# A change to a kernel

A Trainium2 kernel in raw Bass. Each change is traced through the code before it is run; then its result is given, and at the end why.

## The inputs

From the reference program:

~~~python
kernel_name = 'mk_lm_tower_d2_tok_ids512_r4_9d9d85'
~~~

The reference program's inputs, by name, type and shape:

~~~text
x: int32 [8, 256]
L0_tok_embed: float32 [8000, 128]
L0_tok_Wq: float32 [4, 128, 128]
L0_tok_bq: float32 [4, 128]
L0_tok_Wk: float32 [4, 128, 128]
L0_tok_bk: float32 [4, 128]
L0_tok_Wv: float32 [4, 128, 128]
L0_tok_bv: float32 [4, 128]
L0_tok_Wo: float32 [4, 128, 128]
L0_tok_bo: float32 [4, 128]
L0_tok_W1: float32 [4, 128, 512]
L0_tok_b1: float32 [4, 512]
L0_tok_W2: float32 [4, 512, 128]
L0_tok_b2: float32 [4, 128]
L0_tok_g1: float32 [4, 128]
L0_tok_be1: float32 [4, 128]
L0_tok_g2: float32 [4, 128]
L0_tok_be2: float32 [4, 128]
L0_tok_gf: float32 [128]
L0_tok_bf: float32 [128]
L0_attn_norm_gamma: float32 [128]
L0_attn_norm_beta: float32 [128]
L0_attn_w_qkv: float32 [128, 48]
L0_attn_w_out: float32 [16, 128]
L0_attn_b_out: float32 [128]
L0_attn_w_conv: float32 [1, 1, 33, 1]
L0_ffn_pin_w: float32 [256, 128]
L0_ffn_pin_b: float32 [128]
L0_ffn_router_w: float32 [128, 8]
L0_ffn_router_b: float32 [8]
L0_ffn_w1: float32 [8, 128, 512]
L0_ffn_b1: float32 [8, 512]
L0_ffn_w2: float32 [8, 512, 128]
L0_ffn_b2: float32 [8, 128]
L0_ffn_pout_w: float32 [128, 256]
L0_ffn_pout_b: float32 [256]
L0_ffn_ln_g: float32 [128]
L0_ffn_ln_b: float32 [128]
L1_attn_Wq: float32 [8, 128, 128]
L1_attn_bq: float32 [8, 128]
L1_attn_Wk: float32 [8, 128, 128]
L1_attn_bk: float32 [8, 128]
L1_attn_Wv: float32 [8, 128, 128]
L1_attn_bv: float32 [8, 128]
L1_attn_Wo: float32 [1024, 128]
L1_ffn_r_w1: float32 [128, 32]
L1_ffn_r_b1: float32 [32]
L1_ffn_r_w2: float32 [32, 3]
L1_ffn_r_b2: float32 [3]
L1_ffn_wq0: float32 [128, 128]
L1_ffn_wk0: float32 [128, 128]
L1_ffn_wv0: float32 [128, 128]
L1_ffn_wo0: float32 [128, 128]
L1_ffn_wq1: float32 [128, 128]
L1_ffn_wk1: float32 [128, 64]
L1_ffn_wv1: float32 [128, 64]
L1_ffn_wo1: float32 [128, 128]
L1_ffn_wq2: float32 [128, 128]
L1_ffn_wk2: float32 [128, 16]
L1_ffn_wv2: float32 [128, 16]
L1_ffn_wo2: float32 [128, 128]
~~~

## The kernel

This version passes the check below. Parts that the changes do not touch are left out, as marked.

~~~python
from contextlib import ExitStack
import concourse.bass as bass
from concourse import mybir
class Names:
    pass
F32 = mybir.dt.float32
BF16 = mybir.dt.bfloat16
I32 = mybir.dt.int32
ACT = mybir.ActivationFunctionType
ALU = mybir.AluOpType
AX = mybir.AxisListType
P = 128
B, S, D = 8, 256, 128
# ... lines 14 to 16 left out
PW = 2 * S
H, DK = 8, 16
# ... lines 19 to 26 left out
class Link:
    def __init__(self, eng, sem):
        self.eng, self.sem, self.n = eng, sem, 0
    def mark(self, ins):
        ins.then_inc(self.sem, 1)
        self.n += 1
        return self.n
    def wait(self, n=None):
        self.eng.wait_ge(self.sem, self.n if n is None else n)
    def step(self, ins):
        self.mark(ins)
        self.wait()
# ... lines 39 to 41 left out
        for key in uses(item):
# ... lines 43 to 93 left out
    kind, at = item[0], item[1]
# ... lines 95 to 98 left out
    if kind in ("V", "MT", "T1", "T2", "C1", "C2", "C4", "C5"):
        return [(kind, at)]
    return []
def emit_stages(nc, m, w, sem, ffn, order, out_dram=None):
# ... lines 103 to 106 left out
        kind = item[:2] if item[0] == "N" else item[0]
# ... lines 108 to 122 left out
        if key in turn:
            bank, n = turn[key]
            eng.wait_ge(sem["lin_ready"][bank], n + 1)
    def done(eng, name, key, each=1, more=0):
        if key in index:
            eng.wait_ge(sem[name], each * (index[key] + 1) - more)
    def read_out(key):
        kind, at = key[0], key[1]
# ... lines 131 to 138 left out
        if kind in ("C1", "C4") and ffn:
# ... lines 140 to 143 left out
        bank, n = turn[key]
        if n:
            eng.wait_ge(*read_out(at_turn[(bank, n - 1)]))
    with nc.Block() as block:
# ... lines 148 to 325 left out
        def _(act):
            chain = Link(act, sem["act_chain"])
            for item in order:
                kind, at = item[0], item[1]
                if kind == "A":
# ... lines 331 to 334 left out
                    for t, key in enumerate((("Aq", g), ("Ak", g))):
# ... lines 336 to 339 left out
                        bias = (m.bq4[:, 0:1] if t == 0 else w.bk) if ffn else 0.0
# ... lines 341 to 399 left out
            chain = Link(dve, sem["dve_chain"])
# ... lines 401 to 546 left out
def emit_norms(nc, m, sem, kinds, res=None, final=None, affine=None, turn=True):
# ... lines 548 to 555 left out
    with nc.Block() as block:
        @block.sync
        def _(sp):
            for dst, src in m.loads:
                sp.dma_start(dst, src).then_inc(sem["loaded"], 16)
            for dst, src in m.loads_ahead:
                sp.dma_start(dst, src).then_inc(sem["loaded_ahead"], 16)
            if m.loads_ahead:
                sp.wait_ge(sem["loaded_ahead"], 16 * len(m.loads_ahead))
        @block.vector
        def _(dve):
            chain = Link(dve, sem["dve_chain"])
            def finish(n):
# ... lines 569 to 574 left out
                T, R = group(m.T, g), group(m.R, g)
                dve.wait_ge(sem["loaded"], 16 * len(m.loads))
# ... lines 577 to 604 left out
            pool.wait_ge(sem["loaded"], 16 * len(m.loads))
# ... lines 606 to 621 left out
        def _(pe):
            for g in range(PAIRS if turn else 0):
                pe.wait_ge(sem["xhat_ready"], index[(last, g)] + 1)
                if g >= 2:
                    pe.wait_ge(sem["xT_ready"], g - 1)
                for i in range(4):
                    ins = pe.transpose(m.bank[g % 2][:, i * P:(i + 1) * P], group(dest[last], g)[:, i], m.ident[:, :])
                ins.then_inc(sem["lin_ready0"], 1)
        @block.scalar
        def _(act):
            act.wait_ge(sem["loaded"], 16 * len(m.loads))
# ... lines 633 to 662 left out
EXPERTS = 8
FREQ = S // 2 + 1
MT_ = B * P
MTOK = MT_ + B
MTILES = B + 1
# ... lines 668 to 686 left out
    bank, before, last, used = {}, {}, {}, {}
# ... lines 688 to 698 left out
        bank[item], before[item] = i, last.get(i)
        last[i], used[i] = item, n
    return bank, before
def token_mixer(nc, m, t, f, sem, settle, banks, stack):
    def sb(name, shape, dt=F32):
        return stack.enter_context(nc.sbuf_tensor(name, shape, dt))
    rows, cols, wqkv = sb("mx_rows", [P, 3, D]), sb("mx_cols", [P, 2]), sb("mx_wqkv", [P, 3 * DK])
    wqk = sb("mx_wqk", [P, KROW + DK])
    wout, wvT, vo = sb("mx_wout", [DK, D]), sb("mx_wvT", [DK, P]), sb("mx_vo", [P, D])
    T, X = sb("mx_T", [P, PAIRS, 4, D]), m.X
# ... lines 709 to 723 left out
    pv, w2 = sb("mx_pv", [P, PAIRS, D]), sb("mx_w2", [P, PAIRS, 2 * D])
# ... lines 725 to 727 left out
    place, before = mixer_places(order)
# ... lines 729 to 737 left out
        kind, g = key[0], key[-1]
# ... lines 739 to 749 left out
    with nc.Block() as block:
        @block.sync
        def _(sp):
            for dst, src in ((rows[:, :, :], t.attn_rows.broadcast_to([P, 3, D])), (cols[:, :], t.attn_cols)):
                sp.dma_start(dst, src).then_inc(sem["mix_rows_loaded"], 16)
            for dst, src in ((wqkv[:, :], t.all["L0_attn_w_qkv"]), (wout[:, :], t.all["L0_attn_w_out"])):
                sp.dma_start(dst, src).then_inc(sem["mix_w_loaded"], 16)
            sp.dma_start(toep[:, :, :], t.taps).then_inc(sem["mix_toep_loaded"], 16)
            sp.dma_start(fwd[:, :, :], t.all["fwd"]).then_inc(sem["mix_fwd_loaded"], 16)
            for dst, src in ((pin[:, :, :], t.all["L0_ffn_pin_w"].rearrange("(r p) n -> p r n", p=P)),
                             (pinb[:, :], t.all["L0_ffn_pin_b"].rearrange("(p a) -> p a", a=1)),
                             (f.rw[:, :], t.all["L0_ffn_router_w"])):
                sp.dma_start(dst, src).then_inc(sem["mix_pin_loaded"], 16)
            sp.wait_ge(sem["padded"], 1)
            for dst, src in f.loads + f.padded:
                sp.dma_start(dst, src).then_inc(sem["experts_ahead"], 16)
            sp.wait_ge(sem["experts_ahead"], 16 * len(f.loads + f.padded))
# ... lines 767 to 869 left out
                    product("B", hf, a, a).then_inc(sem["b_ready"], 1)
# ... lines 871 to 913 left out
        def _(act):
            act.wait_ge(sem["mix_rows_loaded"], 32)
            for item in order:
# ... lines 917 to 944 left out
                elif kind == "VW":
                    act.wait_ge(sem["vw_ready"], g + 1)
                    act.activation(flat(pairof(vw, g)), bank_of(item), ACT.Copy).then_inc(sem["vw_copied"], 1)
# ... lines 948 to 951 left out
                elif kind == "E31":
# ... lines 953 to 955 left out
                    for i in range(4):
                        ins = act.activation(e1[:, g, i // 2, i % 2, :], bank[:, S + i * LM:S + (i + 1) * LM], ACT.Exp,
                                             bias=nmax[:, g, 1 + i:2 + i], accum_out=sums[:, g, 2 + i:3 + i])
                    ins.then_inc(sem["exp31_ready"], 1)
                elif kind == "AT":
                    act.wait_ge(sem["a2_turned"], g + 1)
                    act.activation(a2T[:, g, :], bank_of(item)[:, 0:P], ACT.Copy).then_inc(sem["a2T_copied"], 1)
                elif kind == "ET":
# ... lines 964 to 967 left out
                    act.activation(e3T[:, g].rearrange("p k n -> p (k n)"), bank[:, 0:2 * P], ACT.Copy).then_inc(sem["e_copied"], 1)
                    act.activation(e1T[:, g].rearrange("p k n -> p (k n)"), bank[:, 2 * P:4 * P], ACT.Copy).then_inc(sem["e_copied"], 1)
# ... lines 970 to 982 left out
                elif kind == "B":
                    _, it, hf = item
                    act.wait_ge(sem["g_ready"], 2 * it + hf + 1)
                    act.activation(gg[:, half[hf], :], pinv_bank("G", hf), ACT.Copy).then_inc(sem["g_copied"], 1)
# ... lines 987 to 1006 left out
                elif kind == "HN":
                    act.wait_ge(sem["h_psum"], PAIRS + 1)
                    act.activation(f.hT[:, MT_:MTOK], bank_of(item)[:, 0:B], ACT.Identity, bias=pinb[:, 0:1]).then_inc(sem["hT_ready"], 1)
        @block.vector
        def _(dve):
            chain = Link(dve, sem["mix_dve"])
# ... lines 1013 to 1034 left out
                    dve.scalar_tensor_tensor(out=d[:, h, :], in0=pinv_bank("B", hf), scalar=-0.25, in1=a7[:, h, :], op0=ALU.mult, op1=ALU.add
                                             ).then_inc(sem["d_ready"], 1)
# ... lines 1037 to 1042 left out
            for item in order:
# ... lines 1044 to 1048 left out
                elif kind == "H":
# ... lines 1050 to 1053 left out
                    dve.tensor_tensor(pairof(m.R, g), T[:, g], bc4(rows[:, 1, :]), ALU.add).then_inc(sem["h_ready"], 1)
# ... lines 1055 to 1093 left out
                elif kind == "Z0":
# ... lines 1095 to 1098 left out
                    dve.reciprocal(allmax[:, 3:4], allmax[:, 2:3]).then_inc(sem["all_max"], 1)
# ... lines 1100 to 1102 left out
                    for src, dst in ((a2T, z), (a2, zT)):
                        dve.tensor_scalar(dst[:, :, :], src[:, :, :], allmax[:, 3:4], None, ALU.mult).then_inc(sem["scaled"], 1)
# ... lines 1105 to 1110 left out
                elif kind == "Y":
                    dve.wait_ge(sem["conv_added"], g + 1)
                    dve.wait_ge(sem["y_ready"], g + 1)
                    for i in range(4):
                        b2, qt = i // 2, i % 2
                        R = m.R[:, 4 * g + i, :]
                        ins = dve.scalar_tensor_tensor(out=R, in0=bank_of(item)[:, (2 * qt + b2) * P:(2 * qt + b2 + 1) * P],
                                                       scalar=sums[:, g, 2 + 2 * qt + b2:3 + 2 * qt + b2], in1=R, op0=ALU.mult, op1=ALU.add)
# ... lines 1119 to 1128 left out
        def _(pool):
            chain = Link(pool, sem["mix_pool"])
            for buf in (a2, w2):
                ins = pool.memset(buf[:, :, :], 0.0)
            ins.then_inc(sem["mix_consts"], 1)
            pool.memset(f.hT[:, MTOK:], 0.0)
# ... lines 1135 to 1138 left out
            for item in order:
# ... lines 1140 to 1149 left out
                elif kind == "N":
# ... lines 1151 to 1156 left out
                    pool.tensor_tensor(pairof(m.R, g), pairof(m.R, g), bc4(rows[:, 2, :]), ALU.add).then_inc(sem["bias_added"], 1)
                elif kind == "SC":
                    pool.wait_ge(sem["row_max"], 1)
                    pool.partition_all_reduce(allmax[:, 0:2], rowcol[:, 8:10], P, bass.bass_isa.ReduceOp.max).then_inc(sem["all_max"], 1)
                elif kind == "R":
                    pool.wait_ge(sem["r_stats"], g + 1)
                    chain.step(pool.tensor_tensor(frs[:, g, :], fve[:, g, :], half8[:, 0, :], ALU.pow))
                    pool.tensor_tensor(fnb[:, g, :], fnb[:, g, :], frs[:, g, :], ALU.mult).then_inc(sem["r_rstd"], 1)
                elif kind == "X":
                    pool.wait_ge(sem["x_ready"], g + 1)
# ... lines 1167 to 1173 stand in the diff
        return stack.enter_context(nc.sbuf_tensor(name, shape, dt))
    f = Names()
    f.hT, f.rw = sb("hT", [P, MTILES * P]), sb("rw", [P, EXPERTS])
    f.rb, f.b2 = sb("rb", [P, 2, EXPERTS]), sb("b2", [EXPERTS, P])
    f.w1, f.w2, f.b1 = sb("w1", [P, 2, 4 * P]), sb("w2", [P, 2, 4, P]), sb("b1", [P, 2, 4])
    f.inv, f.inv8 = sb("inv", [P, 2 * S]), sb("inv8", [P, B, S])
    f.pout, f.poutb, f.ramp = sb("pout", [P, 2, P]), sb("poutb", [P, P]), sb("ramp", [P, S])
    def up_weights(j, expert):
        return ((f.w1[:, j, :], t.all["L0_ffn_w1"][expert].rearrange("a p n -> (a p) n")),
                (f.b1[:, j, :], t.all["ffn_b1"][expert].rearrange("a p n -> (a p) n")))
    def w2_weights(j, expert):
        return f.w2[:, j], t.all["L0_ffn_w2"][expert].rearrange("a (c p) n -> p (a c) n", p=P)
    f.up_weights, f.w2_weights = up_weights, w2_weights
    f.loads = up_weights(0, slice(0, 1)) + (w2_weights(0, slice(0, 1)),) + up_weights(1, slice(1, 2)) + (
        (f.rb[:, :, :], t.all["router_rows"].broadcast_to([P, 2, EXPERTS])), (f.b2[:, :], t.all["L0_ffn_b2"]),
        (f.inv[:, :], t.all["inv"]), (f.pout[:, :, :], t.all["L0_ffn_pout_w"].rearrange("p (r n) -> p r n", r=2)))
    f.padded = ((f.inv8[0:B, :, :], t.all["inv8"]), (f.poutb[0:2, :], t.all["L0_ffn_pout_b"].rearrange("(r n) -> r n", r=2)),
# ... lines 1191 to 1202 stand in the diff
    inv, inv8, pout, poutb, ramp = f.inv, f.inv8, f.pout, f.poutb, f.ramp
# ... lines 1204 to 1227 stand in the diff
                        for r in range(2):
                            pe.matmul(o, yT[:, i % 2, r * S + kt * P:r * S + (kt + 1) * P], pout[:, r, :], start=(r == 0), stop=False)
                        ins = pe.matmul(o, ramp[:, kt * P:(kt + 1) * P], poutb[:, :], start=False, stop=True)
                    ins.then_inc(sem["ot_ready"], 1)
                elif kind == "TR":
                    pe.wait_ge(sem["xhat_ready"], i + 1)
                    if i >= 2:
                        pe.wait_ge(sem["xT_ready"], i - 1)
                    for k in range(4):
                        ins = pe.transpose(banks[:, 6 + i % 2, k * P:(k + 1) * P], m.T[:, 4 * i + k, :], m.ident[:, :])
# ... lines 1238 to 1243 stand in the diff
                    if i >= 2:
                        act.wait_ge(sem["ot_ready"], i - 1)
                    act.activation(yT[:, i % 2, :], banks[:, i % 2, :], ACT.Copy).then_inc(sem["irf_copied"], 1)
                elif kind == "XH":
                    act.wait_ge(sem["g_rstd"], i + 1)
                    for k in range(4):
                        ins = act.activation(m.X[:, 4 * i + k, :], banks[:, 2 + i, k * P:(k + 1) * P], ACT.Identity,
                                             scale=rs[:, 0, i, k:k + 1], bias=nb[:, 0, i, k:k + 1])
                    ins.then_inc(sem["ot_copied"], 1)
                elif kind == "T":
                    act.wait_ge(sem["rstd_ready"], i + 1)
                    for k in range(4):
                        ins = act.activation(m.T[:, 4 * i + k, :], m.R[:, 4 * i + k, :], ACT.Identity,
                                             scale=rs[:, 1, i, k:k + 1], bias=nb[:, 1, i, k:k + 1])
                    ins.then_inc(sem["xhat_ready"], 1)
                elif kind == "TR":
                    act.wait_ge(sem["lin_ready0"], i + 1)
# ... lines 1261 to 1267 stand in the diff
                chain.step(ins)
                for k in range(4):
                    ins = dve.bn_aggr(mv[:, n, i, k, :], stats[:, k, :])
# ... lines 1271 to 1273 left out
            for kind, i in order:
                if kind == "SG":
                    dve.wait_ge(sem["ot_ready"], 2 * i + 2)
                    statistics(0, i, lambda k: banks[:, 2 + i, k * P:(k + 1) * P]).then_inc(sem["g_stats"], 1)
                elif kind == "AF":
                    dve.wait_ge(sem["ot_copied"], i + 1)
                    dve.wait_ge(sem["bias_added"], i + 1)
                    chain.step(dve.tensor_tensor(pairof(m.X, i), pairof(m.X, i), bc4(gamma), ALU.mult))
                    chain.step(dve.tensor_tensor(pairof(m.R, i), pairof(m.R, i), pairof(m.X, i), ALU.add))
                    statistics(1, i, lambda k: m.R[:, 4 * i + k, :]).then_inc(sem["stats_ready"], 1)
        @block.gpsimd
        def _(pool):
            chain = Link(pool, sem["pool_chain"])
            pool.wait_ge(sem["loaded"], 16 * len(m.loads))
            for i in range(PAIRS):
                pool.tensor_tensor(pairof(m.R, i), pairof(m.R, i), bc4(beta), ALU.add).then_inc(sem["bias_added"], 1)
            for kind, i in order:
                if kind in ("SG", "AF"):
                    n = int(kind == "AF")
                    pool.wait_ge(sem["stats_ready"] if n else sem["g_stats"], i + 1)
# ... lines 1294 to 1456 stand in the diff
    s, f = np.arange(S)[:, None], np.arange(FREQ)[None, :]
    turn = 2 * np.pi * ((s * f) % S) / S
    fwd = np.concatenate([np.cos(turn), -np.sin(turn)], axis=1) / np.sqrt(S)
# ... lines 1460 to 1468 left out
WIDE_SEMS = ("heads_loaded vo_copied lin_ready0 lin_ready1 q_ready v_ready sc_ready max_ready "
             "exp_ready turned0 turned1 turned_dve turned_act av_ready added rows_ready dve_chain pool_chain act_chain").split()
# ... lines 1471 to 1478 left out
def wide_attention(nc, m, t, sem, settle, banks, stack, last_loads):
    def sb(name, shape, dt=F32):
        return stack.enter_context(nc.sbuf_tensor(name, shape, dt))
# ... lines 1482 to 1501 left out
        for _ in range(2):
# ... lines 1503 to 1509 left out
    def turn_of_heads(next_heads):
# ... lines 1511 to 1517 left out
        with nc.Block() as block:
            @block.sync
            def _(sp):
                if next_heads is not None:
                    for j in range(2):
                        sp.wait_ge(sem["q_ready"], 8 * (j + 1))
                        sp.wait_ge(sem["vo_copied"], 2 * j + 2)
                        for dst, src in head_loads(t, m, j, next_heads[j]):
                            sp.dma_start(dst, src).then_inc(sem["heads_loaded"], 16)
                    sp.wait_ge(sem["heads_loaded"], 16 * 2 * HEAD_LOADS)
                else:
                    for dst, src in last_loads:
                        sp.dma_start(dst, src).then_inc(sem["heads_loaded"], 16)
                    sp.wait_ge(sem["heads_loaded"], 16 * len(last_loads))
            @block.gpsimd
            def _(pool):
                if next_heads is None:
                    pool.memset(m.packed[MROW:MROW + 3, 1, :, :, :], 1.0)
# ... lines 1536 to 1597 left out
            def _(act):
                chain = Link(act, sem["act_chain"])
                for item in order:
                    if item[0] == "VO":
                        j = item[1]
                        act.activation(bv_wide[:, j, :], cols[:, j, 2:3].broadcast_to([P, D]), ACT.Copy).then_inc(sem["rows_ready"], 1)
                        chain.step(act.mul(qb[:, j:j + 1], cols[:, j, 0:1], scale))
                        ready(act, item)
                        act.activation(vo[:, j, :], lin[:, turn[item][0], 0:D], ACT.Copy).then_inc(sem["vo_copied"], 1)
                        act.activation(bvo[:, j, :], lin[:, turn[item][0], D:2 * D], ACT.Copy).then_inc(sem["vo_copied"], 1)
# ... lines 1608 to 1613 left out
                    elif item[0] == "SC":
# ... lines 1615 to 1620 left out
                        for qt in range(2):
                            ins = act.activation(probs[:, n % 3, qt, :], sc[:, n % 2, qt * S:(qt + 1) * S], ACT.Exp,
                                                 bias=nmax[:, n % 2, qt:qt + 1], accum_out=sums[:, n % 4, qt:qt + 1])
# ... lines 1624 to 1632 left out
            def _(dve):
                chain = Link(dve, sem["dve_chain"])
# ... lines 1635 to 1676 left out
def route_memory(nc, t, stack):
    r = Names()
    def sb(name, shape):
        return stack.enter_context(nc.sbuf_tensor(name, shape, F32))
    r.w1, r.b1, r.w2 = sb("r_w1", [P, RH]), sb("r_b1", [RH, 1]), sb("r_w2", [RH, OPTIONS])
    r.rows, r.wall = sb("r_rows", [P, 2, OPTIONS]), sb("wall", [P, OPTIONS, 4 * D])
    r.mean, r.r1 = sb("r_mean", [P, B]), sb("r1", [RH, B])
    r.lg, r.key, r.hot = sb("r_lg", [B, OPTIONS]), sb("r_key", [B, OPTIONS]), sb("r_hot", [B, OPTIONS])
    r.top, r.diag, r.ones = sb("r_top", [B, 2]), sb("r_diag", [B, B, OPTIONS]), sb("r_ones", [B, P])
    r.spread = sb("r_spread", [P, B, OPTIONS])
    r.loads = ((r.w1[:, :], t.all["L1_ffn_r_w1"]), (r.b1[:, :], t.all["L1_ffn_r_b1"].rearrange("(p a) -> p a", a=1)),
               (r.w2[:, :], t.all["L1_ffn_r_w2"]), (r.rows[:, :, :], t.all["route_rows"].broadcast_to([P, 2, OPTIONS])),
               (r.wall[:, :, :], t.all["gqa_w"]))
    return r
def choose_attention(nc, m, r, sem, banks):
    rb1, rw1, rw2, rows, mean, r1 = r.b1, r.w1, r.w2, r.rows, r.mean, r.r1
    lg, key, hot, top, diag, ones, spread = r.lg, r.key, r.hot, r.top, r.diag, r.ones, r.spread
# ... lines 1694 to 1714 left out
        def _(act):
            act.activation(m.v[:, :, :, DK + 1:SLOT], m.ident[:, 0:1].unsqueeze(2).unsqueeze(3).broadcast_to([P, TILES, H, SLOT - DK - 1]),
                           ACT.Copy, scale=0.0)
            act.activation(m.v[:, :, :, DK:DK + 1], m.ident[:, 0:1].unsqueeze(2).unsqueeze(3).broadcast_to([P, TILES, H, 1]),
                           ACT.Copy, scale=0.0, bias=1.0)
        @block.tensor
        def _(pe):
            pe.wait_ge(sem["mean_ready"], 1)
            pe.matmul(banks[0:RH, 0, 0:B], rw1[:, :], mean[:, :], start=True, stop=True).then_inc(sem["r1_ready"], 1)
            pe.wait_ge(sem["r1_copied"], 1)
            pe.matmul(banks[0:B, 1, 0:OPTIONS], r1[:, :], rw2[:, :], start=True, stop=True).then_inc(sem["r2_ready"], 1)
            pe.wait_ge(sem["hot_ready"], 1)
            pe.matmul(banks[:, 2, 0:B * OPTIONS], ones[:, :], diag[:, :, :].rearrange("p b o -> p (b o)"), start=True, stop=True
                      ).then_inc(sem["spread_ready"], 1)
def chosen_attention(nc, m, r, sem, out):
# ... lines 1730 to 1732 left out
    def choose(dve, chain, g):
        for o in range(OPTIONS):
            for b in (2 * g, 2 * g + 1):
                dst, scale = m.wsel[:, b].rearrange("p i n -> p (i n)"), r.spread[:, b, o:o + 1]
# ... lines 1737 to 1749 left out
def counters(nc, stack, names):
    made = [(n, stack.enter_context(nc.semaphore(n))) for n in names]
    first, last = made[0][1].num, made[-1][1].num
# ... lines 1753 to 1758 left out
def build(nc, t, out):
    with ExitStack() as stack:
        def sb(name, shape, dt=F32):
            return stack.enter_context(nc.sbuf_tensor(name, shape, dt))
        names = list(dict.fromkeys(LAYER_SEMS + NORM_SEMS + MIX_SEMS + MOE_SEMS + WIDE_SEMS + ROUTE_SEMS))
        s, all_sems = counters(nc, stack, names)
        sem = dict(s)
# ... lines 1766 to 1771 left out
        def settle():
            nc.all_engine_barrier(sems_to_clear=all_sems)
        m = Names()
        m.loads, m.loads_ahead = [], []
        m.ident, m.identb, m.mhalf = sb("ident", [P, P]), sb("identb", [P, P], BF16), sb("mhalf", [P, 4])
        m.R, m.xT = sb("R", [P, TILES, D]), sb("xT", [P, TOK])
        m.rows = sb("rows", [P, 3, D])
        banks = stack.enter_context(nc.psum_tensor("banks", [P, 8, PW], F32))
        m.norm_scratch = (sb("n_stats", [P, 4, 6]), sb("n_mv", [P, 3, 4, 2]), sb("n_vareps", [P, 3, 4]), sb("n_rstd", [P, 3, 4]),
                          sb("n_nmean", [P, 3, 4]))
        m.bank = [banks[:, 0, :], banks[:, 1, :]]
        sb("spare", [P, 56])
        with ExitStack() as small:
            tok_transformer(nc, m, t, sem, settle, banks, small)
        m.T, m.X = sb("T", [P, TILES, D]), sb("X", [P, TILES, D])
        m.loads = [(m.rows[:, 0:2, :], t.all["ffn_rows"].broadcast_to([P, 2, D]))]
# ... lines 1788 to 1797 left out
        route = route_memory(nc, t, stack)
# ... lines 1799 to 1802 left out
        m.loads, m.loads_ahead = [], []
        emit_norms(nc, m, sem, ("X",))
# ... lines 1805 to 1810 left out
def packed_memory(nc, stack, prefix):
    return stack.enter_context(nc.sbuf_tensor(prefix + "packed", [P, 2, PAIRS, H, PW], BF16))
def attention_memory(nc, m, banks, stack, prefix):
    def sb(name, shape, dt=F32):
        return stack.enter_context(nc.sbuf_tensor(prefix + name, shape, dt))
# ... lines 1816 to 1834 left out
LAYER_PAIRS = LAYERS * PAIRS
PERIOD = 26.631
PLACES = {
# ... lines 1838 to 1866 left out
def places_of(engine):
    rows = [(PERIOD * g + at, step, g) for step, at in PLACES[engine] for g in range(LAYER_PAIRS)]
    last = LAYER_PAIRS - PAIRS
    return [(step, g) for _, step, g in sorted(rows) if (g < last or step not in ("C5", "C5c")) and (g < PAIRS or step != "RB")]
def token_layers(nc, m, t, sem, banks, stack):
    def sb(name, shape, dt=F32):
        return stack.enter_context(nc.sbuf_tensor(name, shape, dt))
# ... lines 1874 to 1880 left out
    for step, g in order["pe"]:
        key = (step, g)
        if key[0] in LIN_STEPS:
# ... lines 1884 to 1898 left out
        if (step, g) in turn:
# ... lines 1900 to 1902 left out
        if step in ("Aq", "Ak"):
# ... lines 1904 to 1909 left out
        if step in ("C1", "C4"):
            return sem["sum_ready"], norm_at[(step, g)] + 1
        return sem[{"V": "v_ready", "C2": "x1T_ready", "C5": "xT_ready"}[step]], g + 1
    with nc.Block() as block:
# ... lines 1914 to 2077 left out
        def _(act):
            chain = Link(act, sem["act_chain"])
            for step, g in order["scalar"]:
                l, p = layer_of(g), g % PAIRS
                if step in ("fq", "pq", "fk", "pk"):
# ... lines 2083 to 2096 left out
                    act.activation(out, lin[turn[("Ak" if k else "Aq", g)][0]], ACT.Identity,
                                   bias=w.col(l, 1) if k else bq4[:, l % 2:l % 2 + 1], scale=1.0 if k else DK ** -0.5
# ... lines 2099 to 2148 left out
            chain = Link(dve, sem["dve_chain"])
# ... lines 2150 to 2278 left out
def tok_transformer(nc, m, t, sem, settle, banks, stack):
    def sb(name, shape, dt=F32):
        return stack.enter_context(nc.sbuf_tensor(name, shape, dt))
# ... lines 2282 to 2294 left out
    w.w1, w.w2 = (lambda l: wff1[:, l % 2, :]), (lambda l: wff2[:, l % 2])
# ... lines 2296 to 2298 left out
        one = slice(l, l + 1)
# ... lines 2300 to 2304 left out
    w.loads = loads_of
# ... lines 2306 to 2308 left out
        def _(sp):
            sp.dma_start(ids[:, :], t.ids).then_inc(sem["w_vec"], 16)
            sp.dma_start(m.ident[:, :], t.ident).then_inc(sem["w_proj"], 16)
            sp.dma_start(pe_sb[:, :, :], t.positions.rearrange("(i p) d -> p i d", p=P)).then_inc(sem["w_bc"], 16)
            n = 1
            sp.dma_start(bo_all[:, :, :], t.tok_rows[:, 1, :].unsqueeze(0).broadcast_to([P, LAYERS, D])).then_inc(sem["w_rest"], 16)
            for _, loads in w.loads(t, 0):
                for dst, src in loads:
                    sp.dma_start(dst, src).then_inc(sem["w_rest"], 16)
                    n += 1
            sp.wait_ge(sem["w_rest"], 16 * n)
        @block.vector
        def _(dve):
            chain = Link(dve, sem["dve_chain"])
# ... lines 2323 to 2328 left out
            dve.memset(m.v[:, :, :, DK:SLOT], 0.0).then_inc(sem["dve_chain"], 1)
# ... lines 2330 to 2344 left out
        def _(pool):
            pool.wait_ge(sem["q_ready"], 1)
            for i in range(TILES):
                pool.indirect_dma_start(m.R[:, i, :], None, t.embed,
                                        bass.IndirectOffsetOnAxis(ap=ids[:, i:i + 1], axis=0)
                                        ).then_inc(gathered[i // 4], 16)
        @block.tensor
        def _(pe):
            pe.wait_ge(sem["w_proj"], 16)
            for g in range(PAIRS):
                pe.wait_ge(sem["sum_ready"], g + 1)
                if g >= 2:
                    pe.wait_ge(sem["xT_ready"], g - 1)
                for i in range(4):
                    ins = pe.transpose(m.lin[g % 2][:, i * P:(i + 1) * P], m.R[:, 4 * g + i, :], m.ident[:, :])
                ins.then_inc(sem["lin_ready"][0], 1)
        @block.scalar
        def _(act):
            act.wait_ge(sem["w_proj"], 16)
            act.activation(m.packed[MROW:MROW + 3, 1, 0:2, :, :].rearrange("p a h n -> p (a h n)"),
                           m.ident[MROW:MROW + 3, 0:1].broadcast_to([3, 2 * H * PW]), ACT.Copy, scale=0.0, bias=1.0)
            for g in range(PAIRS):
                act.wait_ge(sem["lin_ready"][0], g + 1)
                act.activation(m.xT[:, g * PW:(g + 1) * PW], m.lin[g % 2], ACT.Copy).then_inc(sem["xT_ready"], 1)
# ... lines 2369 to 2410 left out
    wide = lambda a: a.reshape(D, -1, 1, DK).repeat(D // a.shape[1], axis=2).reshape(D, D)
# ... lines 2412 to 2418 left out
    t.ids, t.ident, t.positions, t.embed = aps["ids"], aps["ident"], aps["positions"], aps["L0_tok_embed"]
# ... lines 2420 to 2425 left out
~~~

## The check

Each version is built for the chip and then run in the instruction-level simulator with its race detector on. The run must end, and the outputs must be finite and agree with the reference within bounds. A version can fail by a data race, a semaphore race, a deadlock, NaN or inf, wrong values, a read of memory that it has not written, or a refusal by the build. The simulator fills memory that was never written with NaN and refuses most reads of bytes that still belong to an earlier tile. The race detector takes semaphore waits and drains, with what follows from them, as order. Queue order serves between TensorE's matmuls and transposes, except in the row-tile case below; on another engine it does not order a compute instruction's write after an earlier compute instruction's read, whatever the distance. It also counts as data races, when nothing orders them, two engines on one PSUM bank and 32-partition quadrant, reads included; two matmuls from different row tiles of one tiling mode into one bank and quadrant; and two Pool instructions in which different Q7 cores both read or both write the same 16 partitions, the cores being counted from each operand's start partition. A wait on an engine's compute instruction covers its earlier compute instructions. Most reads of SBUF or PSUM bytes last written under another tensor's name are refused, padding included.

## Change 1, to the kernel above

~~~diff
--- before.py
+++ after.py
@@ -1167,7 +1167,7 @@
                     pool.tensor_tensor(pairof(m.R, g), pairof(m.R, g), pairof(X, g), ALU.add)
     settle()
 MOE_SEMS = ("logits_ready chosen weights_exp gates_ready gates_turned gates_copied "
-            "bias_ready bias_added_moe experts_loaded w2_odd up_ready hid_ready down_ready down_added irf_ready irf_copied ot_ready ot_copied g_stats g_rstd "
+            "bias_ready bias_added_moe up_loaded w2_loaded up_ready hid_ready down_ready down_added irf_ready irf_copied ot_ready ot_copied g_stats g_rstd "
             "dve_chain pool_chain act_chain").split()
 def expert_memory(nc, t, stack):
     def sb(name, shape, dt=F32):
@@ -1191,12 +1191,20 @@
                 (f.ramp[0:2, :], t.all["ramp"]))
     return f
 def back_order():
-    return [("IR", 0), ("IR", 1), ("OP", 0), ("IR", 2), ("OP", 1), ("SG", 0), ("IR", 3), ("OP", 2), ("XH", 0), ("IR", 4), ("OP", 3), ("SG", 1),
+    return [("DN", 0), ("DN", 1), ("IR", 0), ("DN", 2), ("IR", 1), ("OP", 0), ("IR", 2), ("OP", 1), ("SG", 0), ("IR", 3), ("OP", 2), ("XH", 0), ("IR", 4), ("OP", 3), ("SG", 1),
             ("IR", 5), ("OP", 4), ("AF", 0), ("XH", 1), ("IR", 6), ("OP", 5), ("SG", 2), ("T", 0), ("IR", 7), ("OP", 6), ("AF", 1), ("XH", 2),
             ("OP", 7), ("TR", 0), ("SG", 3), ("T", 1), ("AF", 2), ("XH", 3), ("TR", 1), ("T", 2), ("AF", 3), ("TR", 2), ("T", 3), ("TR", 3)]
-def back_to_tokens(nc, m, f, sem, banks, acc, stack):
+def frequency_experts(nc, m, t, f, sem, settle, banks, stack):
     def sb(name, shape, dt=F32):
         return stack.enter_context(nc.sbuf_tensor(name, shape, dt))
+    hT, rw, rb, b2, w1, w2, b1 = f.hT, f.rw, f.rb, f.b2, f.w1, f.w2, f.b1
+    lg, oh1, oh2, key = (sb(n, [P, MTILES, EXPERTS]) for n in ("lg", "oh1", "oh2", "key"))
+    gates = sb("gates", [P, EXPERTS, MTILES])
+    top = sb("top", [P, 6, MTILES])
+    gT = sb("gT", [EXPERTS, MTILES * P])
+    acc = sb("acc", [P, MTILES, D])
+    hid = sb("hid", [P, 2, 4, MTOK])
+    spare = ((0, 4, 7), (4, 4, 6), (8, 1, 5))
     yT = sb("yT", [P, 2, 2 * S])
     stats, mv, ve = sb("bk_stats", [P, 4, 6]), sb("bk_mv", [P, 2, PAIRS, 4, 2]), sb("bk_ve", [P, 2, PAIRS, 4])
     rs, nb = sb("bk_rs", [P, 2, PAIRS, 4]), sb("bk_nb", [P, 2, PAIRS, 4])
@@ -1204,24 +1212,142 @@
     order = back_order()
     pairof = lambda buf, g: buf[:, 4 * g:4 * g + 4, :]
     gamma, beta = m.rows[:, 0, :], m.rows[:, 1, :]
+    def tiles_down(e, part):
+        tiles = list(range(MTILES)) if e < EXPERTS - 1 else [B] + list(range(B))
+        return tiles[4 * part:4 * part + 4]
+    def last_added(b):
+        return 3 * (EXPERTS - 1) + (b + 1) // 4 + 1
+    def one(e):
+        return slice(e, e + 1)
+    def route(dve):
+        chain = Link(dve, sem["dve_chain"])
+        wide = lambda x: x.unsqueeze(2).broadcast_to([P, MTILES, EXPERTS])
+        every = lambda x: x.unsqueeze(1).broadcast_to([P, MTILES, EXPERTS])
+        dve.wait_ge(sem["logits_ready"], 1)
+        chain.step(dve.tensor_tensor(lg[:, :, :], banks[:, 6, 0:MTILES * EXPERTS].rearrange("p (i e) -> p i e", e=EXPERTS),
+                                     every(rb[:, 0, :]), ALU.add))
+        for k, oh in enumerate((oh1, oh2)):
+            chain.step(dve.tensor_reduce(top[:, k, :], lg[:, :, :], AX.X, ALU.max))
+            chain.step(dve.tensor_tensor(key[:, :, :], lg[:, :, :], wide(top[:, k, :]), ALU.is_equal))
+            chain.step(dve.tensor_tensor(key[:, :, :], key[:, :, :], every(rb[:, 1, :]), ALU.mult))
+            chain.step(dve.tensor_reduce(top[:, 3, :], key[:, :, :], AX.X, ALU.max))
+            chain.step(dve.tensor_tensor(oh[:, :, :], key[:, :, :], wide(top[:, 3, :]), ALU.is_equal))
+            if k == 0:
+                chain.step(dve.scalar_tensor_tensor(out=lg[:, :, :], in0=oh[:, :, :], scalar=-3.0e38, in1=lg[:, :, :],
+                                                    op0=ALU.mult, op1=ALU.add))
+        dve.tensor_tensor(top[:, 2, :], top[:, 1, :], top[:, 0, :], ALU.subtract).then_inc(sem["chosen"], 1)
+        dve.wait_ge(sem["weights_exp"], 1)
+        chain.step(dve.tensor_scalar(top[:, 4, :], top[:, 2, :], 1.0, None, ALU.add))
+        chain.step(dve.reciprocal(top[:, 4, :], top[:, 4, :]))
+        chain.step(dve.tensor_tensor(top[:, 5, :], top[:, 2, :], top[:, 4, :], ALU.mult))
+        chain.step(dve.tensor_tensor(oh1[:, :, :], oh1[:, :, :], wide(top[:, 4, :]), ALU.mult))
+        chain.step(dve.tensor_tensor(oh2[:, :, :], oh2[:, :, :], wide(top[:, 5, :]), ALU.mult))
+        dve.tensor_tensor(gates[:, :, :].rearrange("p e i -> p i e"), oh1[:, :, :], oh2[:, :, :], ALU.add
+                          ).then_inc(sem["gates_ready"], 1)
+        for n, (i0, cn, bank) in enumerate(spare):
+            dve.wait_ge(sem["bias_ready"], n + 1)
+            dve.tensor_copy(acc[:, i0:i0 + cn, :].rearrange("p i d -> p (i d)"), banks[:, bank, 0:cn * P]
+                            ).then_inc(sem["bias_added_moe"], 1)
+        dve.wait_ge(sem["bias_added_moe"], len(spare))
+        return chain
     with nc.Block() as block:
         @block.sync
         def _(sp):
+            def up_load(e):
+                if e >= 2:
+                    sp.wait_ge(sem["hid_ready"], 9 * (e - 1))
+                if e >= 3:
+                    sp.wait_ge(sem["up_loaded"], 32 * (e - 2))
+                for dst, src in f.up_weights(e % 2, one(e)):
+                    sp.dma_start(dst, src).then_inc(sem["up_loaded"], 16)
+            def w2_load(e):
+                if e >= 2:
+                    sp.wait_ge(sem["down_ready"], 3 * (e - 1))
+                    sp.wait_ge(sem["w2_loaded"], 16 * (e - 1))
+                sp.dma_start(*f.w2_weights(e % 2, one(e))).then_inc(sem["w2_loaded"], 16)
+            w2_load(1)
+            up_load(2)
+            for e in range(2, EXPERTS):
+                if e + 1 < EXPERTS:
+                    up_load(e + 1)
+                w2_load(e)
             for dst, src in m.loads:
                 sp.dma_start(dst, src).then_inc(sem["loaded"], 16)
             for dst, src in m.loads_ahead:
                 sp.dma_start(dst, src).then_inc(sem["loaded_ahead"], 16)
+            sp.wait_ge(sem["up_loaded"], 32 * (EXPERTS - 2))
+            sp.wait_ge(sem["w2_loaded"], 16 * (EXPERTS - 1))
+            sp.wait_ge(sem["loaded"], 16 * len(m.loads))
             sp.wait_ge(sem["loaded_ahead"], 16 * len(m.loads_ahead))
         @block.tensor
         def _(pe):
+            def up(e):
+                j = e % 2
+                if e >= 2:
+                    pe.wait_ge(sem["up_loaded"], 32 * (e - 1))
+                for c in range(4):
+                    for k in range(2):
+                        n = 9 * e + 2 * c + k
+                        if n >= 4:
+                            pe.wait_ge(sem["hid_ready"], n - 3)
+                        pe.matmul(banks[:, n % 4, :], w1[:, j, c * P:(c + 1) * P], hT[:, k * PW:(k + 1) * PW],
+                                  start=True, stop=True).then_inc(sem["up_ready"], 1)
+                n = 9 * e + 8
+                pe.wait_ge(sem["hid_ready"], n - 3)
+                for c in range(4):
+                    ins = pe.matmul(banks[:, n % 4, c * B:(c + 1) * B], w1[:, j, c * P:(c + 1) * P],
+                                    hT[:, MT_:MTOK], start=True, stop=True)
+                ins.then_inc(sem["up_ready"], 1)
+            def down(e, part):
+                j, n = e % 2, 3 * e + part
+                if part == 0:
+                    pe.wait_ge(sem["hid_ready"], 9 * (e + 1))
+                    if e:
+                        pe.wait_ge(sem["w2_loaded"], 16 * e)
+                if n >= 2:
+                    pe.wait_ge(sem["down_added"], n - 1)
+                for k, i in enumerate(tiles_down(e, part)):
+                    rows = P if i < B else B
+                    for c in range(4):
+                        ins = pe.matmul(banks[0:rows, 4 + n % 2, k * P:(k + 1) * P], hid[:, j, c, i * P:i * P + rows], w2[:, j, c, :],
+                                        start=(c == 0), stop=(c == 3))
+                ins.then_inc(sem["down_ready"], 1)
+            for i in range(MTILES):
+                ins = pe.matmul(banks[:, 6, i * EXPERTS:(i + 1) * EXPERTS], hT[:, i * P:(i + 1) * P], rw[:, :],
+                                start=True, stop=True)
+            ins.then_inc(sem["logits_ready"], 1)
+            up(0)
+            pe.wait_ge(sem["gates_ready"], 1)
+            for i0, cn, bank in spare:
+                for i in range(cn):
+                    ins = pe.transpose(banks[0:EXPERTS, bank, i * P:(i + 1) * P], gates[:, :, i0 + i], m.ident[:, :])
+                ins.then_inc(sem["gates_turned"], 1)
+            up(1)
+            for n, (i0, cn, bank) in enumerate(spare):
+                pe.wait_ge(sem["gates_copied"], n + 1)
+                for i in range(cn):
+                    c = (i0 + i) * P
+                    ins = pe.matmul(banks[:, bank, i * P:(i + 1) * P], gT[:, c:c + P], b2[:, :], start=True, stop=True)
+                ins.then_inc(sem["bias_ready"], 1)
+            pe.wait_ge(sem["bias_added_moe"], len(spare))
+            for e in range(EXPERTS - 1):
+                for part in range(3):
+                    down(e, part)
+                if e + 2 < EXPERTS:
+                    up(e + 2)
             for kind, i in order:
-                if kind == "IR":
+                if kind == "DN":
+                    down(EXPERTS - 1, i)
+                elif kind == "IR":
                     if i >= 2:
                         pe.wait_ge(sem["irf_copied"], i - 1)
+                    pe.wait_ge(sem["down_added"], last_added(i))
                     pe.matmul(banks[:, i % 2, :], acc[:, i, :], inv[:, :], start=True, stop=False)
                     pe.matmul(banks[:, i % 2, 0:S], acc[:, B, :], inv8[:, i, :], start=False, stop=True).then_inc(sem["irf_ready"], 1)
                 elif kind == "OP":
                     pe.wait_ge(sem["irf_copied"], i + 1)
+                    if i == 0:
+                        pe.wait_ge(sem["down_added"], 3 * EXPERTS)
                     for kt in range(2):
                         c = ((i % 2) * 2 + kt) * P
                         o = banks[:, 2 + i // 2, c:c + P]
@@ -1238,6 +1364,31 @@
                     ins.then_inc(sem["lin_ready0"], 1)
         @block.scalar
         def _(act):
+            for e in range(EXPERTS):
+                j = e % 2
+                if e >= 2:
+                    act.wait_ge(sem["up_loaded"], 32 * (e - 1))
+                    act.wait_ge(sem["down_ready"], 3 * (e - 1))
+                for c in range(4):
+                    for k in range(2):
+                        n = 9 * e + 2 * c + k
+                        if n == 5:
+                            act.wait_ge(sem["chosen"], 1)
+                            act.activation(top[:, 2, :], top[:, 2, :], ACT.Exp).then_inc(sem["weights_exp"], 1)
+                        if n == 11:
+                            for i, (i0, cn, bank) in enumerate(spare):
+                                act.wait_ge(sem["gates_turned"], i + 1)
+                                act.activation(gT[:, i0 * P:(i0 + cn) * P], banks[0:EXPERTS, bank, 0:cn * P], ACT.Copy
+                                               ).then_inc(sem["gates_copied"], 1)
+                        act.wait_ge(sem["up_ready"], n + 1)
+                        act.activation(hid[:, j, c, k * PW:(k + 1) * PW], banks[:, n % 4, :], ACT.Gelu,
+                                       bias=b1[:, j, c:c + 1]).then_inc(sem["hid_ready"], 1)
+                n = 9 * e + 8
+                act.wait_ge(sem["up_ready"], n + 1)
+                for c in range(4):
+                    ins = act.activation(hid[:, j, c, MT_:MTOK], banks[:, n % 4, c * B:(c + 1) * B], ACT.Gelu,
+                                         bias=b1[:, j, c:c + 1])
+                ins.then_inc(sem["hid_ready"], 1)
             for kind, i in order:
                 if kind == "IR":
                     act.wait_ge(sem["irf_ready"], i + 1)
@@ -1261,7 +1412,19 @@
                     act.activation(m.xT[:, i * PW:(i + 1) * PW], banks[:, 6 + i % 2, :], ACT.Copy).then_inc(sem["xT_ready"], 1)
         @block.vector
         def _(dve):
-            chain = Link(dve, sem["dve_chain"])
+            chain = route(dve)
+            for e in range(EXPERTS):
+                for part in range(3):
+                    n = 3 * e + part
+                    dve.wait_ge(sem["down_ready"], n + 1)
+                    if e:
+                        dve.wait_ge(sem["down_added"], n - 2)
+                    for k, i in enumerate(tiles_down(e, part)):
+                        rows = P if i < B else B
+                        a = acc[0:rows, i, :]
+                        ins = dve.scalar_tensor_tensor(out=a, in0=banks[0:rows, 4 + n % 2, k * P:(k + 1) * P],
+                                                       scalar=gates[0:rows, e, i:i + 1], in1=a, op0=ALU.mult, op1=ALU.add)
+                    ins.then_inc(sem["down_added"], 1)
             def statistics(n, i, source):
                 for k in range(4):
                     ins = dve.bn_stats(stats[:, k, :], source(k))
@@ -1294,163 +1457,6 @@
                     chain.step(pool.tensor_tensor(rs[:, n, i, :], ve[:, n, i, :], m.mhalf[:, :], ALU.pow))
                     pool.tensor_tensor(nb[:, n, i, :], nb[:, n, i, :], rs[:, n, i, :], ALU.mult
                                        ).then_inc(sem["rstd_ready"] if n else sem["g_rstd"], 1)
-def frequency_experts(nc, m, t, f, sem, settle, banks, stack):
-    def sb(name, shape, dt=F32):
-        return stack.enter_context(nc.sbuf_tensor(name, shape, dt))
-    hT, rw, rb, b2, w1, w2, b1 = f.hT, f.rw, f.rb, f.b2, f.w1, f.w2, f.b1
-    up_weights, w2_weights = f.up_weights, f.w2_weights
-    lg, oh1, oh2, key = (sb(n, [P, MTILES, EXPERTS]) for n in ("lg", "oh1", "oh2", "key"))
-    gates = sb("gates", [P, EXPERTS, MTILES])
-    top = sb("top", [P, 6, MTILES])
-    gT = sb("gT", [EXPERTS, MTILES * P])
-    acc = sb("acc", [P, MTILES, D])
-    hid = sb("hid", [P, 2, 4, MTOK])
-    spare = ((0, 4, 7), (4, 4, 6), (8, 1, 5))
-    def one(expert):
-        return bass.ds(expert, 1)
-    def route(dve):
-        chain = Link(dve, sem["dve_chain"])
-        wide = lambda x: x.unsqueeze(2).broadcast_to([P, MTILES, EXPERTS])
-        every = lambda x: x.unsqueeze(1).broadcast_to([P, MTILES, EXPERTS])
-        dve.wait_ge(sem["logits_ready"], 1)
-        chain.step(dve.tensor_tensor(lg[:, :, :], banks[:, 6, 0:MTILES * EXPERTS].rearrange("p (i e) -> p i e", e=EXPERTS),
-                                     every(rb[:, 0, :]), ALU.add))
-        for k, oh in enumerate((oh1, oh2)):
-            chain.step(dve.tensor_reduce(top[:, k, :], lg[:, :, :], AX.X, ALU.max))
-            chain.step(dve.tensor_tensor(key[:, :, :], lg[:, :, :], wide(top[:, k, :]), ALU.is_equal))
-            chain.step(dve.tensor_tensor(key[:, :, :], key[:, :, :], every(rb[:, 1, :]), ALU.mult))
-            chain.step(dve.tensor_reduce(top[:, 3, :], key[:, :, :], AX.X, ALU.max))
-            chain.step(dve.tensor_tensor(oh[:, :, :], key[:, :, :], wide(top[:, 3, :]), ALU.is_equal))
-            if k == 0:
-                chain.step(dve.scalar_tensor_tensor(out=lg[:, :, :], in0=oh[:, :, :], scalar=-3.0e38, in1=lg[:, :, :],
-                                                    op0=ALU.mult, op1=ALU.add))
-        dve.tensor_tensor(top[:, 2, :], top[:, 1, :], top[:, 0, :], ALU.subtract).then_inc(sem["chosen"], 1)
-        dve.wait_ge(sem["weights_exp"], 1)
-        chain.step(dve.tensor_scalar(top[:, 4, :], top[:, 2, :], 1.0, None, ALU.add))
-        chain.step(dve.reciprocal(top[:, 4, :], top[:, 4, :]))
-        chain.step(dve.tensor_tensor(top[:, 5, :], top[:, 2, :], top[:, 4, :], ALU.mult))
-        chain.step(dve.tensor_tensor(oh1[:, :, :], oh1[:, :, :], wide(top[:, 4, :]), ALU.mult))
-        chain.step(dve.tensor_tensor(oh2[:, :, :], oh2[:, :, :], wide(top[:, 5, :]), ALU.mult))
-        dve.tensor_tensor(gates[:, :, :].rearrange("p e i -> p i e"), oh1[:, :, :], oh2[:, :, :], ALU.add
-                          ).then_inc(sem["gates_ready"], 1)
-        for n, (i0, cn, bank) in enumerate(spare):
-            dve.wait_ge(sem["bias_ready"], n + 1)
-            dve.tensor_copy(acc[:, i0:i0 + cn, :].rearrange("p i d -> p (i d)"), banks[:, bank, 0:cn * P]
-                            ).then_inc(sem["bias_added_moe"], 1)
-        dve.wait_ge(sem["bias_added_moe"], len(spare))
-    def turn_of_experts(even, odd, ahead, first=False):
-        with nc.Block() as block:
-            @block.sync
-            def _(sp):
-                sp.dma_start(*w2_weights(1, one(odd))).then_inc(sem["w2_odd"], 16)
-                if ahead is not None:
-                    for j in range(2):
-                        sp.wait_ge(sem["hid_ready"], 9 * (j + 1))
-                        for dst, src in up_weights(j, one(ahead[j])):
-                            sp.dma_start(dst, src).then_inc(sem["experts_loaded"], 16)
-                    sp.wait_ge(sem["down_ready"], 3)
-                    sp.dma_start(*w2_weights(0, one(ahead[0]))).then_inc(sem["experts_loaded"], 16)
-                    sp.wait_ge(sem["experts_loaded"], 16 * 5)
-                sp.wait_ge(sem["w2_odd"], 16)
-            @block.tensor
-            def _(pe):
-                def up(j):
-                    for c in range(4):
-                        for k in range(2):
-                            n = 9 * j + 2 * c + k
-                            if n >= 4:
-                                pe.wait_ge(sem["hid_ready"], n - 3)
-                            pe.matmul(banks[:, n % 4, :], w1[:, j, c * P:(c + 1) * P], hT[:, k * PW:(k + 1) * PW],
-                                      start=True, stop=True).then_inc(sem["up_ready"], 1)
-                    n = 9 * j + 8
-                    pe.wait_ge(sem["hid_ready"], n - 3)
-                    for c in range(4):
-                        ins = pe.matmul(banks[:, n % 4, c * B:(c + 1) * B], w1[:, j, c * P:(c + 1) * P],
-                                        hT[:, MT_:MTOK], start=True, stop=True)
-                    ins.then_inc(sem["up_ready"], 1)
-                def down(j):
-                    pe.wait_ge(sem["hid_ready"], 9 * (j + 1))
-                    for i in range(MTILES):
-                        n = 3 * j + i // 4
-                        if i % 4 == 0 and n >= 2:
-                            pe.wait_ge(sem["down_added"], n - 1)
-                        rows = P if i < B else B
-                        out = banks[0:rows, 4 + n % 2, (i % 4) * P:(i % 4 + 1) * P]
-                        for c in range(4):
-                            ins = pe.matmul(out, hid[:, j, c, i * P:i * P + rows], w2[:, j, c, :], start=(c == 0), stop=(c == 3))
-                        if i % 4 == 3 or i == B:
-                            ins.then_inc(sem["down_ready"], 1)
-                if first:
-                    for i in range(MTILES):
-                        ins = pe.matmul(banks[:, 6, i * EXPERTS:(i + 1) * EXPERTS], hT[:, i * P:(i + 1) * P], rw[:, :],
-                                        start=True, stop=True)
-                    ins.then_inc(sem["logits_ready"], 1)
-                up(0)
-                if first:
-                    pe.wait_ge(sem["gates_ready"], 1)
-                    for i0, cn, bank in spare:
-                        for i in range(cn):
-                            ins = pe.transpose(banks[0:EXPERTS, bank, i * P:(i + 1) * P], gates[:, :, i0 + i], m.ident[:, :])
-                        ins.then_inc(sem["gates_turned"], 1)
-                up(1)
-                if first:
-                    for n, (i0, cn, bank) in enumerate(spare):
-                        pe.wait_ge(sem["gates_copied"], n + 1)
-                        for i in range(cn):
-                            c = (i0 + i) * P
-                            ins = pe.matmul(banks[:, bank, i * P:(i + 1) * P], gT[:, c:c + P], b2[:, :], start=True, stop=True)
-                        ins.then_inc(sem["bias_ready"], 1)
-                    pe.wait_ge(sem["bias_added_moe"], len(spare))
-                down(0)
-                pe.wait_ge(sem["w2_odd"], 16)
-                down(1)
-            @block.scalar
-            def _(act):
-                for j in range(2):
-                    for c in range(4):
-                        for k in range(2):
-                            n = 9 * j + 2 * c + k
-                            if first and n == 5:
-                                act.wait_ge(sem["chosen"], 1)
-                                act.activation(top[:, 2, :], top[:, 2, :], ACT.Exp).then_inc(sem["weights_exp"], 1)
-                            if first and n == 11:
-                                for i, (i0, cn, bank) in enumerate(spare):
-                                    act.wait_ge(sem["gates_turned"], i + 1)
-                                    act.activation(gT[:, i0 * P:(i0 + cn) * P], banks[0:EXPERTS, bank, 0:cn * P], ACT.Copy
-                                                   ).then_inc(sem["gates_copied"], 1)
-                            act.wait_ge(sem["up_ready"], n + 1)
-                            act.activation(hid[:, j, c, k * PW:(k + 1) * PW], banks[:, n % 4, :], ACT.Gelu,
-                                           bias=b1[:, j, c:c + 1]).then_inc(sem["hid_ready"], 1)
-                    n = 9 * j + 8
-                    act.wait_ge(sem["up_ready"], n + 1)
-                    for c in range(4):
-                        ins = act.activation(hid[:, j, c, MT_:MTOK], banks[:, n % 4, c * B:(c + 1) * B], ACT.Gelu,
-                                             bias=b1[:, j, c:c + 1])
-                    ins.then_inc(sem["hid_ready"], 1)
-            @block.vector
-            def _(dve):
-                if first:
-                    route(dve)
-                for j in range(2):
-                    for i in range(MTILES):
-                        n = 3 * j + i // 4
-                        if i % 4 == 0:
-                            dve.wait_ge(sem["down_ready"], n + 1)
-                            if j:
-                                dve.wait_ge(sem["down_added"], n - 2)
-                        rows = P if i < B else B
-                        a = acc[0:rows, i, :]
-                        ins = dve.scalar_tensor_tensor(out=a, in0=banks[0:rows, 4 + n % 2, (i % 4) * P:(i % 4 + 1) * P],
-                                                       scalar=gates[0:rows, one((even, odd)[j]), i], in1=a,
-                                                       op0=ALU.mult, op1=ALU.add)
-                        if i % 4 == 3 or i == B:
-                            ins.then_inc(sem["down_added"], 1)
-        settle()
-    turn_of_experts(0, 1, (2, 3), first=True)
-    with nc.Fori(1, EXPERTS // 2 - 1) as pair:
-        turn_of_experts(2 * pair, 2 * pair + 1, (2 * pair + 2, 2 * pair + 3))
-    turn_of_experts(EXPERTS - 2, EXPERTS - 1, None)
-    back_to_tokens(nc, m, f, sem, banks, acc, stack)
     settle()
 def moe_constants():
     import numpy as np
~~~

### Trace

1. Hunks in order.
- `MOE_SEMS`: `experts_loaded` and `w2_odd` go; `up_loaded` and `w2_loaded` come.
- `back_order`: adds `("DN", 0..2)`. `frequency_experts` takes over the body of `back_to_tokens`, with buffers `acc`, `hid`, `gates`, `yT`. `tiles_down` and `last_added` are new, and `route` returns its `chain`.
- Sync: `up_load` for experts 2 to 7 and `w2_load` for experts 1 to 7, then `m.loads`, `m.loads_ahead`.
- TensorE: `up` on banks 0-3, `down` on banks 4-5, spares on 5-7, then the back half on banks 0-7.
- ScalarE: one loop over 8 experts. VectorE: 24 groups of `acc` updates, then the statistics.
- The `Fori`, three kinds of expert block and the settles between them are removed.

2. Up weights. Is `w1[:, j]` overwritten while in use? `up_load(2)` waits `hid_ready` 9 and writes slot 0. Expert 0's ninth increment comes after ScalarE met `up_ready` 9, so TensorE and ScalarE have both finished with `w1`/`b1` slot 0. `up_load(3)` waits `hid_ready` 18 and `up_loaded` 32. `up_load(7)` waits `hid_ready` 54 (expert 5 done) and `up_loaded` 160. Each pair of DMAs has fully landed before the next pair is issued, so the Trainium skill's warning in "DMA: Bandwidth & Descriptors" about two DMAs in flight on one semaphore does not bite across experts. The consumers wait `32 * (e - 1)`: 32 for expert 2, 192 for expert 7. The six loaded experts give 192, which the final sync wait also names.

3. Down weights. `w2_load(1)` has no wait, and slot 1 is not in `f.loads`. `w2_load(2)` waits `down_ready` 3 and `w2_loaded` 16. `w2_load(7)` waits `down_ready` 18, which is expert 5's last group, and `w2_loaded` 96. `down(e)` waits `16 * e`: 16, 32, ..., 112. These agree with seven loads, one outstanding at a time.

4. Can the order hang? TensorE runs up0, up1, down0, up2, down1, up3, and so on. Sync runs w2(1), up(2), up(3), w2(2), up(4), w2(3). up3 needs 64 on `up_loaded`; `up_load(3)` needs `hid_ready` 18, from up1. down2 needs w2(2), which needs `down_ready` 3 from down0. `up_load(4)` needs `hid_ready` 27, from up2, which precedes down1, up3 and down2 on TensorE. ScalarE at expert 2 waits `down_ready` 3, met before up2. At e = 7, w2(7) needs `down_ready` 18 from down5, ahead of down6 and down7. No cycle appears.

5. Banks 0-3. Matmul n writes bank `n % 4` after `hid_ready` n - 3, which says the read of n - 4 is finished. The counter runs 0 to 71: at n = 9, bank 1 waits 6 and n = 5 was its last use. At n = 71, bank 3 waits 68. `hid[:, j]` at expert 2 is rewritten only after `down_ready` 3, and at expert 7 after 18. All close.

6. Spares. The logits use bank 6; the gate transposes start after `gates_ready`. Down matmuls on banks 4 and 5 start after `bias_added_moe` 3, so bank 5's bias copy has been read. Group n of down waits `down_added` n - 1, freeing bank `4 + n % 2` from group n - 2. For n = 21 that wait is 20, for n = 23 it is 22.

7. VectorE on `acc`. The guard is
`if e: dve.wait_ge(sem["down_added"], n - 2)`,
meaning groups 0 to n - 3 are complete. For experts 0 to 6, part p always covers the same tiles, so the previous writer of a tile is group n - 3. At n = 3, tiles 0-3 were last written by group 0 and the wait is 1. At n = 20, tile 8 was last written by group 17 and the wait is 18. Those close.

8. Expert 7 has another order: `[B] + list(range(B))` is 8, 0, 1, ..., 7. Its parts are [8, 0, 1, 2], [3, 4, 5, 6] and [7]. Does the same distance hold?
- n = 22, tiles 3-6: tile 3's last writer is group 18, tiles 4-6's is 19. The wait is 20, groups 0-19. Closed.
- n = 23, tile 7: last writer group 19, wait 21. Closed.
- n = 21, tiles 0-2: last writer group 18, wait 19. Closed.
- n = 21, tile 8: last writer is expert 6 part 2, group 20. The wait of 19 covers groups 0-18 only.

9. Might another wait cover group 20, which needs `down_added` 21? VectorE at n = 21 waits `down_ready` 22. TensorE's group 21 waited `hid_ready` 72, `w2_loaded` 112 and `down_added` 20. The 20 covers groups up to 19. ScalarE's 72nd increment depends on `down_ready` 18 and `up_ready` 72; sync's w2(7) depends on `down_ready` 18 and `w2_loaded` 96. None carries 21. Group 20 is one instruction, writing `acc[0:8, 8, :]`; the next VectorE instruction has `in1=a` on exactly those bytes and writes them back. Nothing but VectorE queue order stands between them. The Trainium skill's "VectorE: DVE Perf Modes" says that the DRAIN does not make a same-engine read-after-write safe, and that AWS's compiler treats one as needing a semaphore. It is a read after write and a write after write that no semaphore orders.

10. Back half. `last_added(0)` = 22, `last_added(3)` = 23, `last_added(7)` = 24; they match the parts of step 8. IR 0 overwrites bank 0, last used by n = 68, after `hid_ready` 72. OP 0 waits `down_added` 24 before banks 2-5, and its start on bank 2 follows the same `hid_ready`. TR uses banks 6 and 7, freed by `bias_added_moe`. DN items are skipped by the other engines, since their branches test other kinds.

11. Chain and pool. The returned `chain` keeps counting on `dve_chain`, so later steps wait for larger values. Pool waits `loaded`, issued after w2(7), and no wait on the way there needs Pool, so lateness does not hang. The targets of `m.loads_ahead` are on left-out lines and carry no verdict. `gates[0:rows, e, i:i + 1]` is a plain `[rows, 1]` scalar operand, legal on VectorE.

12. Weighing. Loads, banks and counts close. The single fault is tile 8 at group 21: the rotated order shortens the rewrite distance from three groups to one while the wait stays at n - 2. The missing edge is absent on every schedule, so the detector should report it as a data race on `acc` before any output comparison.

Verdict before the run: it fails with a data race (chance of passing: 5 in 100).

### Result

The version failed with a data race.

~~~text
RaceCondition: Single-core race (core 0)
READ(acc) without proper synchronization with prior op WRITE(acc) which is DVE instruction #1324, but this READ is only synchronized with DVE instructions through #1323.
Prior Instruction I-10676 : DVE TensorScalarPtr wait:S[down_added]>=18 out=[dt.float32@acc_set+1024:[[1152, 8], [1, 128]]] in=[dt.float32@banks_set+2048:[[4096, 8], [1, 128]], dt.float32@gates_set+62:[[72, 8], [1, 1]], dt.float32@acc_set+1024:[[1152, 8], [1, 128]]] op0=AluOpType.mult reverse0=False op1=AluOpType.add reverse1=False apply_transpose=False is_tensor_scalar_addr=False is_scalar_tensor_tensor=True is_tensor_tensor_scan=False negate_second_output=False  update:S[down_added]++1
Current Instruction I-10679 : DVE TensorScalarPtr wait:S[down_added]>=19 out=[dt.float32@acc_set+1024:[[1152, 8], [1, 128]]] in=[dt.float32@banks_set+2560:[[4096, 8], [1, 128]], dt.float32@gates_set+71:[[72, 8], [1, 1]], dt.float32@acc_set+1024:[[1152, 8], [1, 128]]] op0=AluOpType.mult reverse0=False op1=AluOpType.add reverse1=False apply_transpose=False is_tensor_scalar_addr=False is_scalar_tensor_tensor=True is_tensor_tensor_scan=False negate_second_output=False 
~~~

## Trying a fix

Steps 8 and 9 found this fault. Prior instruction #1324, with wait 18, is group 20; the current one, with wait 19, is group 21 on `acc[0:8, 8, :]`. Coverage ends at #1323, so group 21 needs `down_added` 21. Groups 22 and 23 are already covered.

~~~diff
--- before.py
+++ after.py
@@ -1419,5 +1419,5 @@
                     dve.wait_ge(sem["down_ready"], n + 1)
                     if e:
-                        dve.wait_ge(sem["down_added"], n - 2)
+                        dve.wait_ge(sem["down_added"], n if e == EXPERTS - 1 and part == 0 else n - 2)
                     for k, i in enumerate(tiles_down(e, part)):
                         rows = P if i < B else B
~~~

Group 21 now waits for `down_added` 21, which group 20's only instruction supplies, so tile 8's read and write follow that write. All 21 counted increments stand earlier in VectorE's order, hence no deadlock and no new count. Every other group keeps its wait, and the rotated order stays. The remaining risk is a hidden fault in the merged block, such as a target of `m.loads_ahead` on left-out lines; the printed waits on banks and weights recount cleanly. Chance of passing: 89 in 100.

The patched version passed the check.

The run confirms that `down_added` 21 at group 21 removes the race and that no second fault shows in the check; the patched version was not run on a chip. The patch cures the fault. It gives up the slack between groups 20 and 21 on VectorE, which the data needs given up, and keeps the rotated order and the merged block.

## Why change 1 failed

The rule, from the check's text, is that VectorE's queue order alone does not order a read after an earlier write; a semaphore wait or a drain has to cover that write. Before the change, each expert took the tiles in the same order, so within a block a tile's last writer was always three groups back, and a settle separated the blocks.

On a chip: the Trainium skill says that the DRAIN does not make a same-engine read-after-write safe, and reports stale reads of a scalar and of a tile's tail. Here both instructions walk the same 128 columns in the same order, a form it does not report; harm is unclear, not run.

The trace in hindsight. Step 8 decided it, by listing the last writer of each tile for groups 21 to 23, and step 9 showed that no indirect wait carries `down_added` 21; both hold. The message settles the claim of step 9. The patched version, which keeps all else, settles the no-cycle claim of step 4 and the bank and load claims of steps 2 to 6 and 10 for the check only. Step 11 left the targets of `m.loads_ahead` open, on left-out lines; the patched version passed the check with them as they stand.

To carry over. When any trip of a loop visits accumulator tiles in another order than the trip before it, recompute for each tile how many groups back its last writer lies, and compare that with the fixed distance in the same-engine wait, indirect waits included.
